# A change to a kernel

A Trainium2 kernel in raw Bass. Each change is traced through the code before it is run; then its result is given, and at the end why.

## The inputs

From the reference program:

~~~python
kernel_name = 'mk_flamingo_gated_d1_seqx_r4_ee90e2'
~~~

The reference program's inputs, by name, type and shape:

~~~text
x: float32 [4, 1024, 256]
ctx_1024: float32 [4, 77, 256]
mask_BxSxS2_ff0: float32 [4, 1024, 77]
g_xattn: float32 [1]
g_ffn: float32 [1]
L0_xattn_Wq: float32 [256, 256]
L0_xattn_Wk: float32 [256, 256]
L0_xattn_Wv: float32 [256, 256]
L0_ffn_P_w: float32 [64, 256]
L0_ffn_U1: float32 [12, 64]
L0_ffn_U2: float32 [12, 64]
L0_ffn_U3: float32 [12, 64]
L0_ffn_W1: float32 [12, 256, 256]
L0_ffn_W2: float32 [12, 256, 256]
L0_ffn_b2: float32 [12, 256]
~~~

## The kernel

This version passes the check below. Parts that the changes do not touch are left out, as marked.

~~~python
from contextlib import ExitStack
import concourse.bass as bass
from concourse import mybir
F32 = mybir.dt.float32
F32R = mybir.dt.float32r
ALU = mybir.AluOpType
ACT = mybir.ActivationFunctionType
AX = mybir.AxisListType
LN_EPS = 1e-5
LOWEST = -3.4028234663852886e38
PICKED = 3.4028234663852886e38
def gated_xattn_and_routed_ffn(nc, x, ctx_t, mask_t, g_xattn, g_ffn, wq, wk_t, wv_t, p_w, u_t, w1_t, w2_t, b2, out):
    P = 128
    B, S, D = x.shape
    SC = mask_t.shape[2]
    L = b2.shape[0]
    KD = D // P
    TILES = B * S // P
    TPB = S // P
    R = 3
    TOPK = 3
    ZW = L + 8 - TOPK
    PAIRS = L // 2
    RING = 4
    STAGES = 6
    ADDR = p_w.shape[0]
    SCALE = 1.0 / float(D) ** 0.5
    BN = nc.vector.BN_STATS_DIM
    assert D == KD * P == 256 and L % 2 == 0 and 2 * D == 512 and S % P == 0
    x_rows = x.rearrange("b (n p) d -> p (b n) d", p=P)
    out_rows = out.rearrange("b (n p) d -> p (b n) d", p=P)
    with ExitStack() as ctx:
        def sb(name, shape, dt=F32):
            return ctx.enter_context(nc.sbuf_tensor(name, shape, dt))
        def ps(name, shape):
            return ctx.enter_context(nc.psum_tensor(name, shape, F32))
        def sem(name):
            return ctx.enter_context(nc.semaphore(name))
        ring = ps("ring", [P, RING, 2 * D])
        turn_ps = ps("turn_ps", [P, 2 * D])
        hturn_ps = ps("hturn_ps", [P, 2 * D])
        att_ps = ps("att_ps", [P, 2 * D])
        bias_ps = ps("bias_ps", [P, 2 * D])
# ... lines 44 to 48 left out
        ctxb = sb("ctxb", [P, KD, B * SC])
        wqb = sb("wqb", [P, KD, D])
        wkb = sb("wkb", [P, KD, D])
        wvb = sb("wvb", [P, KD, D])
        pwb = sb("pwb", [ADDR, D])
        utb = sb("utb", [ADDR, R * L])
        b2b = sb("b2b", [L, D])
        gates = sb("gates", [P, 2])
        tg = sb("tg", [P, 2])
        b2g = sb("b2g", [L, D])
        kt = sb("kt", [P, KD, B * SC])
        qk = sb("qk", [P, KD, B * SC])
        vb = sb("vb", [SC, B, D])
        pu_hi = sb("pu_hi", [P, KD, R * L], F32R)
        pu_lo = sb("pu_lo", [P, KD, R * L], F32R)
        wstage = sb("wstage", [P, STAGES, KD, 2 * D])
        w1_hi = sb("w1_hi", [P, KD, L * D], F32R)
        w1_lo = sb("w1_lo", [P, KD, L * D], F32R)
# ... lines 67 to 78 left out
        inv_sum = sb("inv_sum", [P, 1])
        probs_t = sb("probs_t", [SC, P])
        stats2 = sb("stats2", [P, BN])
        mv2 = sb("mv2", [P, 2])
        var2 = sb("var2", [P, 1])
        rstd2 = sb("rstd2", [P, 1])
        xn2 = sb("xn2", [P, D])
        x2_hi = sb("x2_hi", [P, KD, P], F32R)
        x2_lo = sb("x2_lo", [P, KD, P], F32R)
        z = sb("z", [P, R, ZW])
        top = sb("top", [P, R, 8])
# ... lines 90 to 94 left out
        zsum = sb("zsum", [P, R])
        zinv = sb("zinv", [P, R])
        comb = sb("comb", [P, R, L])
        comb_old = sb("comb_old", [P, R - 1, L])
        acc1 = sb("acc1", [P, 2, D])
        hsum = sb("hsum", [P, D])
        hid = sb("hid", [P, D])
        h_hi = sb("h_hi", [P, KD, P], F32R)
        h_lo = sb("h_lo", [P, KD, P], F32R)
        c3_t = sb("c3_t", [L, P])
        acc2 = sb("acc2", [P, 2, D])
        outb = sb("outb", [P, 1, D])
        qk_in = sem("qk_in")
        wv_in = sem("wv_in")
        gates_in = sem("gates_in")
        route_in = sem("route_in")
        b2_in = sem("b2_in")
# ... lines 112 to 118 left out
        fills_ready = sem("fills_ready")
# ... lines 120 to 125 left out
        qk_ready = sem("qk_ready")
        vb_ready = sem("vb_ready")
        b2g_ready = sem("b2g_ready")
        pu_hi_ready = sem("pu_hi_ready")
        pu_lo_ready = sem("pu_lo_ready")
        w_hi_ready = sem("w_hi_ready")
        w_lo_ready = sem("w_lo_ready")
        t1_done = sem("t1_done")
        scores_done = sem("scores_done")
        pt_done = sem("pt_done")
        pv_done = sem("pv_done")
        t2_done = sem("t2_done")
        z_done = sem("z_done")
        m1_done = sem("m1_done")
        ht_done = sem("ht_done")
        c3t_done = sem("c3t_done")
        bias_done = sem("bias_done")
        m2_done = sem("m2_done")
        xn1t_ready = sem("xn1t_ready")
        probs_ready = sem("probs_ready")
        probst_ready = sem("probst_ready")
        x2hi_ready = sem("x2hi_ready")
        ez_ready = sem("ez_ready")
        hid_ready = sem("hid_ready")
        hhi_ready = sem("hhi_ready")
        c3t_ready = sem("c3t_ready")
        parts1_ready = sem("parts1_ready")
        stats1_ready = sem("stats1_ready")
        xn1_ready = sem("xn1_ready")
        scores_ready = sem("scores_ready")
        inv_ready = sem("inv_ready")
        x1_ready = sem("x1_ready")
        parts2_ready = sem("parts2_ready")
        stats2_ready = sem("stats2_ready")
        xn2_ready = sem("xn2_ready")
        x2lo_ready = sem("x2lo_ready")
# ... lines 162 to 167 left out
        comb_ready = sem("comb_ready")
        comb_old_ready = sem("comb_old_ready")
        c1_done = sem("c1_done")
        hsum_ready = sem("hsum_ready")
        hlo_ready = sem("hlo_ready")
        start2_ready = sem("start2_ready")
        c2_done = sem("c2_done")
        out_ready = sem("out_ready")
        rstd1_ready = sem("rstd1_ready")
        rstd2_ready = sem("rstd2_ready")
        out_stored = sem("out_stored")
        FIRST, SECOND = 2, 4
        REST = (TILES - SECOND) // 4
        block = ctx.enter_context(nc.Block())
        def pair_cols(c):
            return slice((c % PAIRS) * 2 * D, (c % PAIRS + 1) * 2 * D)
        BEFORE = [(-2, True, False, False, False), (-1, True, True, False, False),
                  (0, True, True, True, False), (1, True, True, True, True)]
        AFTER = [(TILES - 2, False, True, True, True), (TILES - 1, False, False, True, True),
                 (TILES, False, False, False, True)]
        LOOP = (2, TILES - 2)
        @block.sync
        def _(sp):
            def load_pair(c):
                src = (w1_t, w2_t)[c // PAIRS].rearrange("(k p) n -> p k n", p=P)[:, :, pair_cols(c)]
                if c >= STAGES:
                    sp.wait_ge(w_lo_ready, c - STAGES + 1)
                sp.dma_start(wstage[:, c % STAGES], src).then_inc(pair_in[c], 16)
            sp.dma_start(ctxb[:, :, :], ctx_t.rearrange("(k p) s -> p k s", p=P)).then_inc(qk_in, 16)
            sp.dma_start(wkb[:, :, :], wk_t.rearrange("(k p) h -> p k h", p=P)).then_inc(qk_in, 16)
            sp.dma_start(xb[:, 0:FIRST, :], x_rows[:, 0:FIRST, :]).then_inc(x_first, 16)
            sp.dma_start(wqb[:, :, :], wq.rearrange("(k p) h -> p k h", p=P)).then_inc(qk_in, 16)
            load_pair(0)
            sp.dma_start(maskb[:, 0:FIRST, :], mask_t[:, 0:FIRST, :]).then_inc(mask_first, 16)
            sp.dma_start(wvb[:, :, :], wv_t.rearrange("(k p) h -> p k h", p=P)).then_inc(wv_in, 16)
            sp.dma_start(gates[:, 0:1], g_xattn.rearrange("(a n) -> a n", a=1).to_broadcast([P, 1])).then_inc(gates_in, 16)
            sp.dma_start(gates[:, 1:2], g_ffn.rearrange("(a n) -> a n", a=1).to_broadcast([P, 1])).then_inc(gates_in, 16)
            load_pair(1)
            sp.dma_start(pwb[:, :], p_w).then_inc(route_in, 16)
            sp.dma_start(utb[:, :], u_t).then_inc(route_in, 16)
            load_pair(2)
            sp.dma_start(b2b[:, :], b2).then_inc(b2_in, 16)
            for c in range(3, PAIRS):
                load_pair(c)
            sp.dma_start(xb[:, FIRST:SECOND, :], x_rows[:, FIRST:SECOND, :]).then_inc(x_second, 16)
            for c in range(PAIRS, 2 * PAIRS):
                load_pair(c)
            sp.dma_start(maskb[:, FIRST:TILES, :], mask_t[:, FIRST:TILES, :]).then_inc(mask_rest, 16)
            for n in range(4):
                part = slice(SECOND + n * REST, SECOND + (n + 1) * REST)
                sp.dma_start(xb[:, part, :], x_rows[:, part, :]).then_inc(x_rest, 16)
            def store(o):
                sp.wait_ge(out_ready, o + 1)
                sp.dma_start(out_rows[:, bass.ds(o, 1), :], outb[:, :, :]).then_inc(out_stored, 16)
            store(0)
            with sp.Fori(1, TILES) as o:
                store(o)
            sp.wait_ge(out_stored, 16 * TILES)
        @block.gpsimd
        def _(pool):
            nc.gpsimd.memset(minus_half[:, :], -0.5).then_inc(fills_ready, 1)
            nc.gpsimd.memset(eps[:, :], LN_EPS).then_inc(fills_ready, 1)
            nc.gpsimd.memset(z[:, :, :], LOWEST).then_inc(fills_ready, 1)
            nc.gpsimd.memset(wanted[:, :, :], LOWEST).then_inc(fills_ready, 1)
            nc.gpsimd.memset(ident[:, :], 0.0).then_inc(fills_ready, 1)
            pool.wait_ge(fills_ready, 5)
            nc.gpsimd.affine_select(out=ident[:, :], in_=ident[:, :], compare_op=ALU.not_equal, fill=1.0,
                                    base=0, pattern=[[-1, P]], channel_multiplier=1).then_inc(ident_ready, 1)
            def rstd(n, stats_ready, mv, var, rs, ready):
                pool.wait_ge(stats_ready, n + 1)
                nc.gpsimd.tensor_tensor(var[:, :], mv[:, 1:2], eps[:, :], ALU.add).then_inc(ready, 1)
                pool.wait_ge(ready, 2 * n + 1)
                nc.gpsimd.tensor_tensor(rs[:, :], var[:, :], minus_half[:, :], ALU.pow).then_inc(ready, 1)
            def first_norm(m):
                rstd(m, stats1_ready, mv1, var1, rstd1, rstd1_ready)
            def second_norm(n):
                rstd(n, stats2_ready, mv2, var2, rstd2, rstd2_ready)
            first_norm(0)
            first_norm(1)
            second_norm(0)
            with pool.Fori(1, TILES - 1) as n:
                first_norm(n + 1)
                second_norm(n)
            second_norm(TILES - 1)
        @block.scalar
        def _(act):
            def gate_values(b):
                act.wait_ge(v_done, b + 1)
                src = ring[0:SC, b, 0:D]
                nc.scalar.activation(vb[:, b, :], src, ACT.Copy, scale=tg[0:SC, 0:1]).then_inc(vb_ready, 1)
            def split_high(c):
                act.wait_ge(pair_in[c], 16)
                src = wstage[:, c % STAGES]
                dst = (w1_hi, w2_hi)[c // PAIRS][:, :, pair_cols(c)]
                gate = 1.0 if c < PAIRS else tg[:, 1:2]
                nc.scalar.activation(dst, src, ACT.Copy, scale=gate).then_inc(w_hi_ready, 1)
            def step(i, norm, attend, first, second):
                n, o = i + 1, i - 1
                def between(values=(), before=(), before2=()):
                    if type(i) is int and i == -1:
                        for b in values:
                            gate_values(b)
                        for c in before:
                            split_high(c)
                    if type(i) is int and i == 0:
                        for c in before2:
                            split_high(c)
                between(before2=(6,))
                if second:
                    act.wait_ge(ht_done, o + 1)
                    nc.scalar.activation(h_hi[:, :, :], hturn_ps[:, 0:D].rearrange("p (k t) -> p k t", k=KD),
                                         ACT.Copy).then_inc(hhi_ready, 1)
                if attend:
                    act.wait_ge(t1_done, n + 1)
                    nc.scalar.activation(xn1_t[:, :, :], turn_ps[:, 0:D].rearrange("p (k t) -> p k t", k=KD),
                                         ACT.Copy).then_inc(xn1t_ready, 1)
                between(values=(0,), before2=(7,))
                if second:
                    act.wait_ge(c3t_done, o + 1)
                    nc.scalar.activation(c3_t[:, :], bias_ps[0:L, 0:P], ACT.Copy).then_inc(c3t_ready, 1)
                if attend:
                    act.wait_ge(scores_ready, 2 * n + 2)
                    nc.scalar.activation(probs[:, :], scores[:, :], ACT.Exp, bias=neg_max[:, 0:1],
                                         accum_out=row_sum[:, 0:1]).then_inc(probs_ready, 1)
                    act.wait_ge(pt_done, n + 1)
                    nc.scalar.activation(probs_t[:, :], turn_ps[0:SC, 0:P], ACT.Copy).then_inc(probst_ready, 1)
                between(values=range(1, B), before=(2, 3), before2=(8, 9, 10, 11))
                if type(i) is int and i == -1:
                    act.wait_ge(pu_done, 1)
                    nc.scalar.activation(pu_hi[:, :, :], bias_ps[:, 0:KD * R * L].rearrange("p (k n) -> p k n", k=KD),
                                         ACT.Copy).then_inc(pu_hi_ready, 1)
                    act.wait_ge(b2_in, 16)
                    nc.scalar.activation(b2g[:, :], b2b[:, :], ACT.Copy, scale=tg[0:L, 1:2]).then_inc(b2g_ready, 1)
                if first:
                    act.wait_ge(hsum_ready, i + 1)
                    nc.scalar.activation(hid[:, :], hsum[:, :], ACT.Gelu).then_inc(hid_ready, 1)
                if attend:
                    act.wait_ge(t2_done, n + 1)
                    nc.scalar.activation(x2_hi[:, :, :], turn_ps[:, 0:D].rearrange("p (k t) -> p k t", k=KD),
                                         ACT.Copy).then_inc(x2hi_ready, 1)
                    between(before=(4, 5))
                    act.wait_ge(zs_ready, n + 1)
                    nc.scalar.activation(ez[:, :, :], zs[:, :, :], ACT.Exp).then_inc(ez_ready, 1)
            act.wait_ge(kt_done, 1)
            for m in range(KD):
                nc.scalar.activation(kt[:, m, :], ring[:, m, 0:B * SC], ACT.Copy).then_inc(kt_ready, 1)
            act.wait_ge(gates_in, 32)
            nc.scalar.activation(tg[:, :], gates[:, :], ACT.Tanh).then_inc(tg_ready, 1)
            act.wait_ge(tg_ready, 1)
            split_high(0)
            act.wait_ge(qk_done, 1)
            for m in range(KD):
                src = (att_ps, hturn_ps)[m][:, 0:B * SC]
                nc.scalar.activation(qk[:, m, :], src, ACT.Copy, scale=SCALE).then_inc(qk_ready, 1)
            split_high(1)
            step(*BEFORE[0])
# ... lines 324 to 331 left out
        def _(dve):
            def split_low(*pairs):
                for c in pairs:
                    dve.wait_ge(w_hi_ready, c + 1)
                    hi = (w1_hi, w2_hi)[c // PAIRS][:, :, pair_cols(c)].bitcast(F32)
                    lo = (w1_lo, w2_lo)[c // PAIRS][:, :, pair_cols(c)]
                    src = wstage[:, c % STAGES]
                    if c < PAIRS:
                        nc.vector.tensor_tensor(lo, src, hi, ALU.subtract).then_inc(w_lo_ready, 1)
                    else:
                        nc.vector.scalar_tensor_tensor(lo, src, tg[:, 1:2], hi, ALU.mult,
                                                       ALU.subtract).then_inc(w_lo_ready, 1)
            def combine1(i, pair, halves=(0, 1)):
                if 0 in halves:
                    dve.wait_ge(m1_done, PAIRS * i + pair + 1)
                for e in (2 * pair + h for h in halves):
                    half = e % 2
                    product = ring[:, pair % RING, half * D:(half + 1) * D]
                    weight = comb[:, 0, e:e + 1]
                    if pair == 0:
                        ins = nc.vector.tensor_scalar(acc1[:, half, :], product, weight, None, ALU.mult)
                    else:
                        dve.wait_ge(c1_done, L * i + e - 1)
                        ins = nc.vector.scalar_tensor_tensor(acc1[:, half, :], product, weight, acc1[:, half, :],
                                                             ALU.mult, ALU.add)
                    ins.then_inc(c1_done, 1)
            def combine2(o, pair, halves=(0, 1)):
                if 0 in halves:
                    dve.wait_ge(m2_done, PAIRS * o + pair + 1)
                for e in (2 * pair + h for h in halves):
                    half = e % 2
                    product = ring[:, (PAIRS + pair) % RING, half * D:(half + 1) * D]
                    weight = comb_old[:, 0, e:e + 1]
                    if e == 1:
                        ins = nc.vector.tensor_scalar(acc2[:, half, :], product, weight, None, ALU.mult)
                    else:
                        if e == 0:
                            dve.wait_ge(start2_ready, o + 1)
                        else:
                            dve.wait_ge(c2_done, L * o + e - 1)
                        ins = nc.vector.scalar_tensor_tensor(acc2[:, half, :], product, weight, acc2[:, half, :],
                                                             ALU.mult, ALU.add)
                    ins.then_inc(c2_done, 1)
            def xtile(t):
                return xb[:, bass.ds(t, 1), :].rearrange("p a d -> p (a d)")
            def step(i, norm, attend, first, second):
                m, n, o = i + 2, i + 1, i - 1
                def one(*halves):
                    if first:
                        combine1(i, *halves)
                def two(*halves):
                    if second:
                        combine2(o, *halves)
                def between(before=(), before2=()):
                    if type(i) is int and i == -1:
                        split_low(*before)
                    if type(i) is int and i == 0:
                        split_low(*before2)
                if first:
                    dve.wait_ge(comb_ready, i + 1)
                one(0)
                if second:
                    dve.wait_ge(hhi_ready, o + 1)
                    nc.vector.tensor_tensor(h_lo[:, :, :], hturn_ps[:, 0:D].rearrange("p (k t) -> p k t", k=KD),
                                            h_hi[:, :, :].bitcast(F32), ALU.subtract).then_inc(hlo_ready, 1)
                one(1)
                if attend:
                    dve.wait_ge(scores_done, n + 1)
                    nc.vector.tensor_tensor(scores[:, :], att_ps[:, 0:SC],
                                            maskb[:, bass.ds(n, 1), :].rearrange("p a s -> p (a s)"),
                                            ALU.add).then_inc(scores_ready, 1)
                one(2, (0,))
                if attend:
                    dve.wait_ge(scores_ready, 2 * n + 1)
                    nc.vector.tensor_reduce(neg_max[:, 0:1], scores[:, :], AX.X, ALU.max,
                                            negate=True).then_inc(scores_ready, 1)
                one(2, (1,))
                between(before=(1,), before2=(6,))
                if norm:
                    nc.vector.bn_stats(stats1[:, :], xtile(m)).then_inc(parts1_ready, 1)
                    dve.wait_ge(parts1_ready, m + 1)
                one(3, (0,))
# ... lines 414 to 416 left out
                if attend:
                    dve.wait_ge(probs_ready, n + 1)
                    nc.vector.reciprocal(inv_sum[:, 0:1], row_sum[:, 0:1]).then_inc(inv_ready, 1)
                between(before2=(7,))
                if second:
                    dve.wait_ge(bias_done, o + 1)
                    nc.vector.tensor_tensor(acc2[:, 0, :], bias_ps[:, D:2 * D], xtile(o),
                                            ALU.add).then_inc(start2_ready, 1)
                one(4)
                if norm:
                    dve.wait_ge(rstd1_ready, 2 * m + 2)
                    nc.vector.tensor_scalar(xn1[:, :], xtile(m), mv1[:, 0:1], rstd1[:, 0:1], ALU.subtract,
                                            ALU.mult).then_inc(xn1_ready, 1)
                if attend:
                    dve.wait_ge(inv_ready, n + 1)
                    dve.wait_ge(pv_done, n + 1)
                    nc.vector.scalar_tensor_tensor(xtile(n), att_ps[:, D:2 * D], inv_sum[:, 0:1], xtile(n),
                                                   ALU.mult, ALU.add).then_inc(x1_ready, 1)
                    dve.wait_ge(x1_ready, n + 1)
                one(5, (0,))
                if attend:
                    nc.vector.bn_stats(stats2[:, :], xtile(n)).then_inc(parts2_ready, 1)
                    dve.wait_ge(parts2_ready, n + 1)
                one(5, (1,))
                if attend:
                    nc.vector.bn_aggr(mv2[:, :], stats2[:, :]).then_inc(stats2_ready, 1)
                if first:
                    dve.wait_ge(c1_done, L * (i + 1))
                    nc.vector.tensor_tensor(hsum[:, :], acc1[:, 0, :], acc1[:, 1, :],
                                            ALU.add).then_inc(hsum_ready, 1)
                two(0, (0,))
                between(before=(2,), before2=(8,))
                if attend:
                    dve.wait_ge(rstd2_ready, 2 * n + 2)
                    nc.vector.tensor_scalar(xn2[:, :], xtile(n), mv2[:, 0:1], rstd2[:, 0:1], ALU.subtract,
                                            ALU.mult).then_inc(xn2_ready, 1)
                two(0, (1,))
                two(1)
                two(2, (0,))
                between(before=(3,), before2=(9,))
                if type(i) is int and i == -1:
                    dve.wait_ge(pu_hi_ready, 1)
                    nc.vector.tensor_tensor(pu_lo[:, :, :], bias_ps[:, 0:KD * R * L].rearrange("p (k n) -> p k n", k=KD),
                                            pu_hi[:, :, :].bitcast(F32), ALU.subtract).then_inc(pu_lo_ready, 1)
                if attend:
                    dve.wait_ge(x2hi_ready, n + 1)
                    nc.vector.tensor_tensor(x2_lo[:, :, :], turn_ps[:, 0:D].rearrange("p (k t) -> p k t", k=KD),
                                            x2_hi[:, :, :].bitcast(F32), ALU.subtract).then_inc(x2lo_ready, 1)
                two(2, (1,))
                two(3, (0,))
                between(before=(4,), before2=(10,))
                if attend:
                    dve.wait_ge(z_done, n + 1)
                    nc.vector.tensor_copy(z[:, :, 0:L], att_ps[:, 128:128 + R * L].rearrange("p (r e) -> p r e", r=R)
                                          ).then_inc(z_read, 1)
                two(3, (1,))
                if attend:
                    dve.wait_ge(fills_ready, 5)
                    dve.wait_ge(z_read, n + 1)
                    for r in range(R):
                        nc.vector.max(top[:, r, :], z[:, r, 0:L]).then_inc(top_ready, 1)
                two(4, (0,))
                between(before=(5,), before2=(11,))
                if attend:
                    dve.wait_ge(top_ready, R * (n + 1))
                    nc.vector.tensor_tensor(zs[:, :, :], z[:, :, 0:L], top[:, :, 0:1].to_broadcast([P, R, L]),
                                            ALU.subtract).then_inc(zs_ready, 1)
                    nc.vector.tensor_copy(wanted[:, :, 0:TOPK], top[:, :, 0:TOPK]).then_inc(wanted_ready, 1)
                two(4, (1,))
                if attend:
                    dve.wait_ge(fills_ready, 5)
                    dve.wait_ge(wanted_ready, n + 1)
                    for r in range(R):
# ... lines 490 to 498 left out
                if attend:
                    dve.wait_ge(weigh_ready, 3 * n + 1)
                    nc.vector.tensor_reduce(zsum[:, :], picked[:, :, :], AX.X, ALU.add).then_inc(weigh_ready, 1)
                if second:
                    dve.wait_ge(c2_done, L * (o + 1))
                    if not (type(o) is int and o == 0):
                        dve.wait_ge(out_stored, 16 * o)
                    nc.vector.tensor_tensor(outb[:, 0, :], acc2[:, 0, :], acc2[:, 1, :],
                                            ALU.add).then_inc(out_ready, 1)
                if first:
                    nc.vector.tensor_copy(comb_old[:, :, :], comb[:, 1:R, :]).then_inc(comb_old_ready, 1)
                if attend:
                    dve.wait_ge(weigh_ready, 3 * n + 2)
                    nc.vector.reciprocal(zinv[:, :], zsum[:, :]).then_inc(weigh_ready, 1)
                if attend:
                    dve.wait_ge(weigh_ready, 3 * n + 3)
                    nc.vector.tensor_tensor(comb[:, :, :], picked[:, :, :],
                                            zinv[:, :].rearrange("p (r a) -> p r a", a=1).to_broadcast([P, R, L]),
                                            ALU.mult).then_inc(comb_ready, 1)
            dve.wait_ge(x_first, 16)
            step(*BEFORE[0])
# ... lines 520 to 533 left out
        def _(pe):
            def values(*batches):
                for b in batches:
                    for k in range(KD):
                        mm = nc.tensor.matmul(ring[0:SC, b, 0:D],
                                              ctxb[:, k, b * SC:(b + 1) * SC], wvb[:, k, :],
                                              start=k == 0, stop=k == KD - 1)
                    mm.then_inc(v_done, 1)
            def turn(dst, src):
                return nc.tensor.transpose(dst, src, ident[0:src.shape[0], 0:src.shape[0]])
            def three_passes(dst, a_hi, a_lo, w_hi, w_lo, cols):
                for k in range(KD):
                    nc.tensor.matmul(dst, a_hi[:, k, :], w_hi[:, k, cols], start=k == 0, stop=False)
                    nc.tensor.matmul(dst, a_hi[:, k, :], w_lo[:, k, cols], start=False, stop=False)
                    mm = nc.tensor.matmul(dst, a_lo[:, k, :], w_hi[:, k, cols], start=False, stop=k == KD - 1)
                return mm
            def mixture1(i, pair, beside_second, settle):
                if pair >= RING:
                    pe.wait_ge(c1_done, L * i + 2 * (pair - RING) + 2)
                elif beside_second:
                    pe.wait_ge(c2_done, L * (i - 2) + 2 * (pair + 2) + 2)
                elif settle:
                    pe.wait_ge(c1_done, L * i)
                three_passes(ring[:, pair % RING, :], x2_hi, x2_lo, w1_hi, w1_lo,
                             slice(2 * pair * D, 2 * (pair + 1) * D)).then_inc(m1_done, 1)
            def mixture2(o, pair, beside_first):
                if pair >= RING:
                    pe.wait_ge(c2_done, L * o + 2 * (pair - RING) + 2)
                elif beside_first:
                    pe.wait_ge(c1_done, L * (o + 1) + 2 * (pair + 2) + 2)
                else:
                    pe.wait_ge(c2_done, L * o)
                three_passes(ring[:, (PAIRS + pair) % RING, :], h_hi, h_lo, w2_hi, w2_lo,
                             slice(2 * pair * D, 2 * (pair + 1) * D)).then_inc(m2_done, 1)
            def step(i, norm, attend, first, second):
                n, o = i + 1, i - 1
                after_first = not (type(i) is int and i < 2)
                def m1(pair):
                    if type(i) is int and i == 0:
                        pe.wait_ge(w_lo_ready, pair + 1)
                    if first:
                        mixture1(i, pair, after_first, type(i) is int and i == 1)
                def m2(pair):
                    if type(i) is int and i == 1:
                        pe.wait_ge(w_lo_ready, PAIRS + pair + 1)
                    if second:
                        mixture2(o, pair, first)
                m1(0)
                if second:
                    pe.wait_ge(hid_ready, o + 1)
                    for k in range(KD):
                        mm = turn(hturn_ps[:, k * P:(k + 1) * P], hid[:, k * P:(k + 1) * P])
                    mm.then_inc(ht_done, 1)
                if attend:
                    pe.wait_ge(xn1_ready, n + 1)
                    for k in range(KD):
                        mm = turn(turn_ps[:, k * P:(k + 1) * P], xn1[:, k * P:(k + 1) * P])
                    mm.then_inc(t1_done, 1)
                if second:
                    pe.wait_ge(comb_old_ready, o + 1)
                    turn(bias_ps[0:L, 0:P], comb_old[:, 1, :]).then_inc(c3t_done, 1)
                m1(1)
                if attend:
                    pe.wait_ge(xn1t_ready, n + 1)
# ... lines 598 to 636 left out
                if attend:
                    pe.wait_ge(xn2_ready, n + 1)
                    for k in range(KD):
                        mm = turn(turn_ps[:, k * P:(k + 1) * P], xn2[:, k * P:(k + 1) * P])
                    mm.then_inc(t2_done, 1)
                m2(2)
                m2(3)
                if attend:
                    if type(i) is int and i == -1:
                        pe.wait_ge(pu_lo_ready, 1)
                    pe.wait_ge(x2lo_ready, n + 1)
                    three_passes(att_ps[:, 128:128 + R * L], x2_hi, x2_lo, pu_hi, pu_lo,
                                 slice(0, R * L)).then_inc(z_done, 1)
                m2(4)
                m2(5)
            pe.wait_ge(qk_in, 48)
            for m in range(KD):
                for k in range(KD):
                    mm = nc.tensor.matmul(ring[:, m, 0:B * SC], wkb[:, k, m * P:(m + 1) * P], ctxb[:, k, :],
                                          start=k == 0, stop=k == KD - 1)
            mm.then_inc(kt_done, 1)
            pe.wait_ge(kt_ready, KD)
            for m in range(KD):
                for k in range(KD):
                    mm = nc.tensor.matmul((att_ps, hturn_ps)[m][:, 0:B * SC], wqb[:, k, m * P:(m + 1) * P],
                                          kt[:, k, :], start=k == 0, stop=k == KD - 1)
            mm.then_inc(qk_done, 1)
            pe.wait_ge(ident_ready, 1)
            pe.wait_ge(qk_ready, KD)
            step(*BEFORE[1])
            pe.wait_ge(b2g_ready, 1)
            pe.wait_ge(vb_ready, B)
            step(*BEFORE[2])
            step(*BEFORE[3])
# ... lines 671 to 674 left out
def kernel(**inputs):
# ... lines 676 to 678 left out
    def turned(a):
        return np.ascontiguousarray(np.asarray(a).T)
    def by_partition(a):
        a = np.asarray(a)
        return np.ascontiguousarray(a.reshape(-1, 128, a.shape[-1]).transpose(1, 0, 2))
# ... lines 684 to 703 left out
    for name, a in arrays.items():
        feeds[f"in_{name}"] = a
        args.append(nc.dram_tensor(f"in_{name}", a.shape, mybir.dt.from_np(a.dtype), kind="ExternalInput").ap())
    out = nc.dram_tensor("out", arrays["x"].shape, F32, kind="ExternalOutput").ap()
# ... lines 708 to 711 left out
~~~

## The check

Each version is built for the chip and then run in the instruction-level simulator with its race detector on. The run must end, and the outputs must be finite and agree with the reference within bounds. A version can fail by a data race, a semaphore race, a deadlock, NaN or inf, wrong values, a read of memory that it has not written, or a refusal by the build. The simulator fills memory that was never written with NaN and refuses most reads of bytes that still belong to an earlier tile. The race detector takes semaphore waits and drains, with what follows from them, as order. Queue order serves between TensorE's matmuls and transposes, except in the row-tile case below; on another engine it does not order a compute instruction's write after an earlier compute instruction's read, whatever the distance. It also counts as data races, when nothing orders them, two engines on one PSUM bank and 32-partition quadrant, reads included; two matmuls from different row tiles of one tiling mode into one bank and quadrant; and two Pool instructions in which different Q7 cores both read or both write the same 16 partitions, the cores being counted from each operand's start partition. A wait on an engine's compute instruction covers its earlier compute instructions. Most reads of SBUF or PSUM bytes last written under another tensor's name are refused, padding included.

## Change 1, to the kernel above

~~~diff
--- before.py
+++ after.py
@@ -23,6 +23,7 @@
     PAIRS = L // 2
     RING = 4
     STAGES = 6
+    Q = 32
     ADDR = p_w.shape[0]
     SCALE = 1.0 / float(D) ** 0.5
     BN = nc.vector.BN_STATS_DIM
@@ -52,15 +53,15 @@
         wvb = sb("wvb", [P, KD, D])
         pwb = sb("pwb", [ADDR, D])
         utb = sb("utb", [ADDR, R * L])
-        b2b = sb("b2b", [L, D])
+        b2b = sb("b2b", [3 * Q, D])
         gates = sb("gates", [P, 2])
         tg = sb("tg", [P, 2])
-        b2g = sb("b2g", [L, D])
+        b2g = sb("b2g", [3 * Q, D], F32R)
+        b2g_tmp = sb("b2g_tmp", [3 * Q, D], F32R)
         kt = sb("kt", [P, KD, B * SC])
         qk = sb("qk", [P, KD, B * SC])
         vb = sb("vb", [SC, B, D])
-        pu_hi = sb("pu_hi", [P, KD, R * L], F32R)
-        pu_lo = sb("pu_lo", [P, KD, R * L], F32R)
+        pu = sb("pu", [P, KD, R * L])
         wstage = sb("wstage", [P, STAGES, KD, 2 * D])
         w1_hi = sb("w1_hi", [P, KD, L * D], F32R)
         w1_lo = sb("w1_lo", [P, KD, L * D], F32R)
@@ -83,6 +84,7 @@
         var2 = sb("var2", [P, 1])
         rstd2 = sb("rstd2", [P, 1])
         xn2 = sb("xn2", [P, D])
+        x2_t = sb("x2_t", [P, KD, P])
         x2_hi = sb("x2_hi", [P, KD, P], F32R)
         x2_lo = sb("x2_lo", [P, KD, P], F32R)
         z = sb("z", [P, R, ZW])
@@ -95,16 +97,18 @@
         zsum = sb("zsum", [P, R])
         zinv = sb("zinv", [P, R])
         comb = sb("comb", [P, R, L])
-        comb_old = sb("comb_old", [P, R - 1, L])
+        comb_old = sb("comb_old", [P, L])
         acc1 = sb("acc1", [P, 2, D])
         hsum = sb("hsum", [P, D])
         hid = sb("hid", [P, D])
         h_hi = sb("h_hi", [P, KD, P], F32R)
         h_lo = sb("h_lo", [P, KD, P], F32R)
-        c3_t = sb("c3_t", [L, P])
+        c3_parts = sb("c3_parts", [P, 3, Q], F32R)
+        c3_t = sb("c3_t", [3 * Q, P], F32R)
         acc2 = sb("acc2", [P, 2, D])
         outb = sb("outb", [P, 1, D])
-        qk_in = sem("qk_in")
+        wk_in = sem("wk_in")
+        wq_in = sem("wq_in")
         wv_in = sem("wv_in")
         gates_in = sem("gates_in")
         route_in = sem("route_in")
@@ -126,8 +130,7 @@
         qk_ready = sem("qk_ready")
         vb_ready = sem("vb_ready")
         b2g_ready = sem("b2g_ready")
-        pu_hi_ready = sem("pu_hi_ready")
-        pu_lo_ready = sem("pu_lo_ready")
+        pu_ready = sem("pu_ready")
         w_hi_ready = sem("w_hi_ready")
         w_lo_ready = sem("w_lo_ready")
         t1_done = sem("t1_done")
@@ -144,10 +147,12 @@
         xn1t_ready = sem("xn1t_ready")
         probs_ready = sem("probs_ready")
         probst_ready = sem("probst_ready")
+        x2t_ready = sem("x2t_ready")
         x2hi_ready = sem("x2hi_ready")
         ez_ready = sem("ez_ready")
         hid_ready = sem("hid_ready")
         hhi_ready = sem("hhi_ready")
+        c3hi_ready = sem("c3hi_ready")
         c3t_ready = sem("c3t_ready")
         parts1_ready = sem("parts1_ready")
         stats1_ready = sem("stats1_ready")
@@ -170,6 +175,8 @@
         c1_done = sem("c1_done")
         hsum_ready = sem("hsum_ready")
         hlo_ready = sem("hlo_ready")
+        c3lo_ready = sem("c3lo_ready")
+        b2glo_ready = sem("b2glo_ready")
         start2_ready = sem("start2_ready")
         c2_done = sem("c2_done")
         out_ready = sem("out_ready")
@@ -186,6 +193,7 @@
         AFTER = [(TILES - 2, False, True, True, True), (TILES - 1, False, False, True, True),
                  (TILES, False, False, False, True)]
         LOOP = (2, TILES - 2)
+        SPREAD = {0: 0, 1: 1, 3: 2, 5: 3, 7: 4, 9: 5}
         @block.sync
         def _(sp):
             def load_pair(c):
@@ -193,10 +201,10 @@
                 if c >= STAGES:
                     sp.wait_ge(w_lo_ready, c - STAGES + 1)
                 sp.dma_start(wstage[:, c % STAGES], src).then_inc(pair_in[c], 16)
-            sp.dma_start(ctxb[:, :, :], ctx_t.rearrange("(k p) s -> p k s", p=P)).then_inc(qk_in, 16)
-            sp.dma_start(wkb[:, :, :], wk_t.rearrange("(k p) h -> p k h", p=P)).then_inc(qk_in, 16)
+            sp.dma_start(ctxb[:, :, :], ctx_t.rearrange("(k p) s -> p k s", p=P)).then_inc(wk_in, 16)
+            sp.dma_start(wkb[:, :, :], wk_t.rearrange("(k p) h -> p k h", p=P)).then_inc(wk_in, 16)
+            sp.dma_start(wqb[:, :, :], wq.rearrange("(k p) h -> p k h", p=P)).then_inc(wq_in, 16)
             sp.dma_start(xb[:, 0:FIRST, :], x_rows[:, 0:FIRST, :]).then_inc(x_first, 16)
-            sp.dma_start(wqb[:, :, :], wq.rearrange("(k p) h -> p k h", p=P)).then_inc(qk_in, 16)
             load_pair(0)
             sp.dma_start(maskb[:, 0:FIRST, :], mask_t[:, 0:FIRST, :]).then_inc(mask_first, 16)
             sp.dma_start(wvb[:, :, :], wv_t.rearrange("(k p) h -> p k h", p=P)).then_inc(wv_in, 16)
@@ -206,7 +214,8 @@
             sp.dma_start(pwb[:, :], p_w).then_inc(route_in, 16)
             sp.dma_start(utb[:, :], u_t).then_inc(route_in, 16)
             load_pair(2)
-            sp.dma_start(b2b[:, :], b2).then_inc(b2_in, 16)
+            for n in range(3):
+                sp.dma_start(b2b[n * Q:n * Q + L, :], b2).then_inc(b2_in, 16)
             for c in range(3, PAIRS):
                 load_pair(c)
             sp.dma_start(xb[:, FIRST:SECOND, :], x_rows[:, FIRST:SECOND, :]).then_inc(x_second, 16)
@@ -230,6 +239,8 @@
             nc.gpsimd.memset(z[:, :, :], LOWEST).then_inc(fills_ready, 1)
             nc.gpsimd.memset(wanted[:, :, :], LOWEST).then_inc(fills_ready, 1)
             nc.gpsimd.memset(ident[:, :], 0.0).then_inc(fills_ready, 1)
+            nc.gpsimd.memset(c3_parts[:, :, :].bitcast(F32), 0.0).then_inc(fills_ready, 1)
+            nc.gpsimd.memset(b2g[:, :].bitcast(F32), 0.0).then_inc(fills_ready, 1)
             pool.wait_ge(fills_ready, 5)
             nc.gpsimd.affine_select(out=ident[:, :], in_=ident[:, :], compare_op=ALU.not_equal, fill=1.0,
                                     base=0, pattern=[[-1, P]], channel_multiplier=1).then_inc(ident_ready, 1)
@@ -255,6 +266,9 @@
                 act.wait_ge(v_done, b + 1)
                 src = ring[0:SC, b, 0:D]
                 nc.scalar.activation(vb[:, b, :], src, ACT.Copy, scale=tg[0:SC, 0:1]).then_inc(vb_ready, 1)
+            def gelu(i):
+                act.wait_ge(hsum_ready, i + 1)
+                nc.scalar.activation(hid[:, :], hsum[:, :], ACT.Gelu).then_inc(hid_ready, 1)
             def split_high(c):
                 act.wait_ge(pair_in[c], 16)
                 src = wstage[:, c % STAGES]
@@ -284,7 +298,7 @@
                 between(values=(0,), before2=(7,))
                 if second:
                     act.wait_ge(c3t_done, o + 1)
-                    nc.scalar.activation(c3_t[:, :], bias_ps[0:L, 0:P], ACT.Copy).then_inc(c3t_ready, 1)
+                    nc.scalar.activation(c3_t[:, :], bias_ps[0:3 * Q, 0:P], ACT.Copy).then_inc(c3t_ready, 1)
                 if attend:
                     act.wait_ge(scores_ready, 2 * n + 2)
                     nc.scalar.activation(probs[:, :], scores[:, :], ACT.Exp, bias=neg_max[:, 0:1],
@@ -294,20 +308,32 @@
                 between(values=range(1, B), before=(2, 3), before2=(8, 9, 10, 11))
                 if type(i) is int and i == -1:
                     act.wait_ge(pu_done, 1)
-                    nc.scalar.activation(pu_hi[:, :, :], bias_ps[:, 0:KD * R * L].rearrange("p (k n) -> p k n", k=KD),
-                                         ACT.Copy).then_inc(pu_hi_ready, 1)
-                    act.wait_ge(b2_in, 16)
-                    nc.scalar.activation(b2g[:, :], b2b[:, :], ACT.Copy, scale=tg[0:L, 1:2]).then_inc(b2g_ready, 1)
+                    nc.scalar.activation(pu[:, :, :], bias_ps[:, 0:KD * R * L].rearrange("p (k n) -> p k n", k=KD),
+                                         ACT.Copy).then_inc(pu_ready, 1)
+                    act.wait_ge(b2_in, 48)
+                    act.wait_ge(fills_ready, 7)
+                    for part, dst in enumerate((b2g, b2g_tmp, b2g)):
+                        rows = slice(part * Q, part * Q + L)
+                        nc.scalar.activation(dst[rows, :], b2b[rows, :], ACT.Copy,
+                                             scale=tg[rows, 1:2]).then_inc(b2g_ready, 1)
                 if first:
-                    act.wait_ge(hsum_ready, i + 1)
-                    nc.scalar.activation(hid[:, :], hsum[:, :], ACT.Gelu).then_inc(hid_ready, 1)
+                    act.wait_ge(comb_ready, i + 1)
+                    nc.scalar.activation(c3_parts[:, 0:2, 0:L], comb[:, 2:3, :].to_broadcast([P, 2, L]),
+                                         ACT.Copy).then_inc(c3hi_ready, 1)
+                alone = type(i) is int and i == 0
+                if first and not alone:
+                    gelu(i)
                 if attend:
                     act.wait_ge(t2_done, n + 1)
+                    nc.scalar.activation(x2_t[:, :, :], turn_ps[:, 0:D].rearrange("p (k t) -> p k t", k=KD),
+                                         ACT.Copy).then_inc(x2t_ready, 1)
                     nc.scalar.activation(x2_hi[:, :, :], turn_ps[:, 0:D].rearrange("p (k t) -> p k t", k=KD),
                                          ACT.Copy).then_inc(x2hi_ready, 1)
                     between(before=(4, 5))
                     act.wait_ge(zs_ready, n + 1)
                     nc.scalar.activation(ez[:, :, :], zs[:, :, :], ACT.Exp).then_inc(ez_ready, 1)
+                if first and alone:
+                    gelu(i)
             act.wait_ge(kt_done, 1)
             for m in range(KD):
                 nc.scalar.activation(kt[:, m, :], ring[:, m, 0:B * SC], ACT.Copy).then_inc(kt_ready, 1)
@@ -361,7 +387,7 @@
                 for e in (2 * pair + h for h in halves):
                     half = e % 2
                     product = ring[:, (PAIRS + pair) % RING, half * D:(half + 1) * D]
-                    weight = comb_old[:, 0, e:e + 1]
+                    weight = comb_old[:, e:e + 1]
                     if e == 1:
                         ins = nc.vector.tensor_scalar(acc2[:, half, :], product, weight, None, ALU.mult)
                     else:
@@ -376,12 +402,22 @@
                 return xb[:, bass.ds(t, 1), :].rearrange("p a d -> p (a d)")
             def step(i, norm, attend, first, second):
                 m, n, o = i + 2, i + 1, i - 1
-                def one(*halves):
-                    if first:
-                        combine1(i, *halves)
-                def two(*halves):
-                    if second:
-                        combine2(o, *halves)
+                alone = type(i) is int and i == 0
+                def one(pair, *halves):
+                    if alone:
+                        if pair in SPREAD:
+                            combine1(i, SPREAD[pair], *halves)
+                    elif first:
+                        combine1(i, pair, *halves)
+                def two(pair, *halves):
+                    if alone:
+                        one(PAIRS + pair, *halves)
+                    elif second:
+                        combine2(o, pair, *halves)
+                def sum1():
+                    dve.wait_ge(c1_done, L * (i + 1))
+                    nc.vector.tensor_tensor(hsum[:, :], acc1[:, 0, :], acc1[:, 1, :],
+                                            ALU.add).then_inc(hsum_ready, 1)
                 def between(before=(), before2=()):
                     if type(i) is int and i == -1:
                         split_low(*before)
@@ -400,12 +436,10 @@
                     nc.vector.tensor_tensor(scores[:, :], att_ps[:, 0:SC],
                                             maskb[:, bass.ds(n, 1), :].rearrange("p a s -> p (a s)"),
                                             ALU.add).then_inc(scores_ready, 1)
-                one(2, (0,))
-                if attend:
                     dve.wait_ge(scores_ready, 2 * n + 1)
                     nc.vector.tensor_reduce(neg_max[:, 0:1], scores[:, :], AX.X, ALU.max,
                                             negate=True).then_inc(scores_ready, 1)
-                one(2, (1,))
+                one(2)
                 between(before=(1,), before2=(6,))
                 if norm:
                     nc.vector.bn_stats(stats1[:, :], xtile(m)).then_inc(parts1_ready, 1)
@@ -423,46 +457,48 @@
                     nc.vector.tensor_tensor(acc2[:, 0, :], bias_ps[:, D:2 * D], xtile(o),
                                             ALU.add).then_inc(start2_ready, 1)
                 one(4)
+                if attend:
+                    dve.wait_ge(inv_ready, n + 1)
+                    dve.wait_ge(pv_done, n + 1)
+                    nc.vector.scalar_tensor_tensor(xtile(n), att_ps[:, D:2 * D], inv_sum[:, 0:1], xtile(n),
+                                                   ALU.mult, ALU.add).then_inc(x1_ready, 1)
                 if norm:
                     dve.wait_ge(rstd1_ready, 2 * m + 2)
                     nc.vector.tensor_scalar(xn1[:, :], xtile(m), mv1[:, 0:1], rstd1[:, 0:1], ALU.subtract,
                                             ALU.mult).then_inc(xn1_ready, 1)
                 if attend:
-                    dve.wait_ge(inv_ready, n + 1)
-                    dve.wait_ge(pv_done, n + 1)
-                    nc.vector.scalar_tensor_tensor(xtile(n), att_ps[:, D:2 * D], inv_sum[:, 0:1], xtile(n),
-                                                   ALU.mult, ALU.add).then_inc(x1_ready, 1)
                     dve.wait_ge(x1_ready, n + 1)
-                one(5, (0,))
+                if first:
+                    dve.wait_ge(c3hi_ready, i + 1)
+                    nc.vector.tensor_tensor(c3_parts[:, 2, 0:L], comb[:, 2, :], c3_parts[:, 0, 0:L].bitcast(F32),
+                                            ALU.subtract).then_inc(c3lo_ready, 1)
                 if attend:
                     nc.vector.bn_stats(stats2[:, :], xtile(n)).then_inc(parts2_ready, 1)
                     dve.wait_ge(parts2_ready, n + 1)
+                one(5, (0,))
+                if attend:
+                    nc.vector.bn_aggr(mv2[:, :], stats2[:, :]).then_inc(stats2_ready, 1)
                 one(5, (1,))
-                if attend:
-                    nc.vector.bn_aggr(mv2[:, :], stats2[:, :]).then_inc(stats2_ready, 1)
-                if first:
-                    dve.wait_ge(c1_done, L * (i + 1))
-                    nc.vector.tensor_tensor(hsum[:, :], acc1[:, 0, :], acc1[:, 1, :],
-                                            ALU.add).then_inc(hsum_ready, 1)
-                two(0, (0,))
-                between(before=(2,), before2=(8,))
+                if first and not alone:
+                    sum1()
                 if attend:
                     dve.wait_ge(rstd2_ready, 2 * n + 2)
                     nc.vector.tensor_scalar(xn2[:, :], xtile(n), mv2[:, 0:1], rstd2[:, 0:1], ALU.subtract,
                                             ALU.mult).then_inc(xn2_ready, 1)
-                two(0, (1,))
+                two(0)
+                between(before=(2,), before2=(8,))
                 two(1)
-                two(2, (0,))
-                between(before=(3,), before2=(9,))
-                if type(i) is int and i == -1:
-                    dve.wait_ge(pu_hi_ready, 1)
-                    nc.vector.tensor_tensor(pu_lo[:, :, :], bias_ps[:, 0:KD * R * L].rearrange("p (k n) -> p k n", k=KD),
-                                            pu_hi[:, :, :].bitcast(F32), ALU.subtract).then_inc(pu_lo_ready, 1)
                 if attend:
                     dve.wait_ge(x2hi_ready, n + 1)
                     nc.vector.tensor_tensor(x2_lo[:, :, :], turn_ps[:, 0:D].rearrange("p (k t) -> p k t", k=KD),
                                             x2_hi[:, :, :].bitcast(F32), ALU.subtract).then_inc(x2lo_ready, 1)
-                two(2, (1,))
+                between(before=(3,), before2=(9,))
+                if type(i) is int and i == -1:
+                    dve.wait_ge(b2g_ready, 3)
+                    nc.vector.scalar_tensor_tensor(b2g[Q:Q + L, :], b2b[Q:Q + L, :], tg[Q:Q + L, 1:2],
+                                                   b2g_tmp[Q:Q + L, :].bitcast(F32), ALU.mult,
+                                                   ALU.subtract).then_inc(b2glo_ready, 1)
+                two(2)
                 two(3, (0,))
                 between(before=(4,), before2=(10,))
                 if attend:
@@ -476,6 +512,8 @@
                     for r in range(R):
                         nc.vector.max(top[:, r, :], z[:, r, 0:L]).then_inc(top_ready, 1)
                 two(4, (0,))
+                if alone:
+                    sum1()
                 between(before=(5,), before2=(11,))
                 if attend:
                     dve.wait_ge(top_ready, R * (n + 1))
@@ -506,7 +544,7 @@
                     nc.vector.tensor_tensor(outb[:, 0, :], acc2[:, 0, :], acc2[:, 1, :],
                                             ALU.add).then_inc(out_ready, 1)
                 if first:
-                    nc.vector.tensor_copy(comb_old[:, :, :], comb[:, 1:R, :]).then_inc(comb_old_ready, 1)
+                    nc.vector.tensor_copy(comb_old[:, :], comb[:, 1, :]).then_inc(comb_old_ready, 1)
                 if attend:
                     dve.wait_ge(weigh_ready, 3 * n + 2)
                     nc.vector.reciprocal(zinv[:, :], zsum[:, :]).then_inc(weigh_ready, 1)
@@ -570,14 +608,21 @@
                 after_first = not (type(i) is int and i < 2)
                 def m1(pair):
                     if type(i) is int and i == 0:
+                        if pair not in SPREAD:
+                            return
+                        pair = SPREAD[pair]
                         pe.wait_ge(w_lo_ready, pair + 1)
                     if first:
                         mixture1(i, pair, after_first, type(i) is int and i == 1)
                 def m2(pair):
+                    if type(i) is int and i == 0:
+                        m1(PAIRS + pair)
                     if type(i) is int and i == 1:
                         pe.wait_ge(w_lo_ready, PAIRS + pair + 1)
                     if second:
                         mixture2(o, pair, first)
+                if first:
+                    pe.wait_ge(x2lo_ready, i + 1)
                 m1(0)
                 if second:
                     pe.wait_ge(hid_ready, o + 1)
@@ -590,8 +635,9 @@
                         mm = turn(turn_ps[:, k * P:(k + 1) * P], xn1[:, k * P:(k + 1) * P])
                     mm.then_inc(t1_done, 1)
                 if second:
-                    pe.wait_ge(comb_old_ready, o + 1)
-                    turn(bias_ps[0:L, 0:P], comb_old[:, 1, :]).then_inc(c3t_done, 1)
+                    pe.wait_ge(c3lo_ready, o + 1)
+                    turn(bias_ps[0:3 * Q, 0:P], c3_parts[:, :, :].rearrange("p n q -> p (n q)").bitcast(F32)
+                         ).then_inc(c3t_done, 1)
                 m1(1)
                 if attend:
                     pe.wait_ge(xn1t_ready, n + 1)
@@ -643,18 +689,21 @@
                 m2(3)
                 if attend:
                     if type(i) is int and i == -1:
-                        pe.wait_ge(pu_lo_ready, 1)
-                    pe.wait_ge(x2lo_ready, n + 1)
-                    three_passes(att_ps[:, 128:128 + R * L], x2_hi, x2_lo, pu_hi, pu_lo,
-                                 slice(0, R * L)).then_inc(z_done, 1)
+                        pe.wait_ge(pu_ready, 1)
+                    pe.wait_ge(x2t_ready, n + 1)
+                    for k in range(KD):
+                        mm = nc.tensor.matmul(att_ps[:, 128:128 + R * L], x2_t[:, k, :], pu[:, k, :],
+                                              start=k == 0, stop=k == KD - 1)
+                    mm.then_inc(z_done, 1)
                 m2(4)
                 m2(5)
-            pe.wait_ge(qk_in, 48)
+            pe.wait_ge(wk_in, 32)
             for m in range(KD):
                 for k in range(KD):
                     mm = nc.tensor.matmul(ring[:, m, 0:B * SC], wkb[:, k, m * P:(m + 1) * P], ctxb[:, k, :],
                                           start=k == 0, stop=k == KD - 1)
             mm.then_inc(kt_done, 1)
+            pe.wait_ge(wq_in, 16)
             pe.wait_ge(kt_ready, KD)
             for m in range(KD):
                 for k in range(KD):
@@ -664,7 +713,7 @@
             pe.wait_ge(ident_ready, 1)
             pe.wait_ge(qk_ready, KD)
             step(*BEFORE[1])
-            pe.wait_ge(b2g_ready, 1)
+            pe.wait_ge(b2glo_ready, 1)
             pe.wait_ge(vb_ready, B)
             step(*BEFORE[2])
             step(*BEFORE[3])
~~~

### Trace

1. Inventory, in diff order.
- `Q = 32`. `b2b`, `b2g` and new `b2g_tmp` have 96 rows, the latter two F32R. `pu` F32 replaces `pu_hi`/`pu_lo`.
- `x2_t` is new. `comb_old` shrinks to [P, L]. `c3_parts` [P, 3, 32] F32R is new, and `c3_t` becomes [96, P] F32R.
- Semaphores: `wk_in`/`wq_in`, `pu_ready`, `x2t_ready`, `c3hi_ready`, `c3lo_ready`, `b2glo_ready`. `SPREAD` is new.
- SP: load order changes and `b2` is loaded three times. Pool: two more memsets.
- ACT: `gelu` becomes a helper and moves to the end of step 0; b2g parts, c3 high parts and the `x2_t` copy are added.
- DVE: `alone` spreads combine1 over step 0 through `one`/`two`; `sum1` moves; x1 goes before xn1; c3 low part and b2g low part are added; `pu_lo` goes.
- PE: `m1`/`m2` use SPREAD at i == 0; the turn reads `c3_parts`; z is a plain F32 product; startup waits change.

2. Startup waits. `wk_in` gets ctx and wk, 32 in all, and PE waits 32. `wq_in` gets 16 and PE waits 16 before it reads `wqb`. `ctxb` is covered by the first wait. Each wait is for a full total, so it closes.

3. Pool fills. There are seven increments now, and `pool.wait_ge(fills_ready, 5)` stays. The fifth memset is `ident`, and all increments come from one engine, so value 5 covers `ident`. DVE's waits for 5 cover `z` and `wanted`, third and fourth. ACT waits 7 before touching `b2g`. Closed.

4. Who fills `b2g`? The zero memset covers 96 rows. ACT writes rows 0..L and 64..64+L, and `b2g_tmp` rows 32..32+L. With L = 12 (SPREAD reaches pair 5) these stay inside their quadrants. `b2b` rows are ready after `b2_in` 48, which is three times 16. DVE waits `b2g_ready` 3, reads only the written rows of `b2b`, `tg` and `b2g_tmp`, and writes `b2g` rows 32..44. PE waits `b2glo_ready` 1, which follows ACT's three through DVE. The parts (hi, lo, hi) meet c3's (hi, hi, lo), which gives hi·hi + hi·lo + lo·hi. Values hold.

5. `c3_parts` over the steps. ACT in step i waits `comb_ready` i+1, then reads `comb[:, 2:3, :]`. DVE overwrites `comb` at the end of step i, after `dve.wait_ge(c3hi_ready, i + 1)`. PE turns tile o = i in step i+1 after `c3lo_ready` o+1. ACT's next write of `c3_parts` in step i+1 comes after `act.wait_ge(c3t_done, o + 1)`, and DVE's follows `c3hi_ready`. The columns L..32 come from the memset, which ACT has waited for. Closed.

6. Does the turn into `bias_ps` lose an order with the removed `comb_old_ready` wait? DVE reads `bias_ps[:, D:2 * D]` in `start2`, which is issued before the c3 low subtract of the same step. `c3lo_ready` therefore covers the previous step's read. ACT's `pu` read of `bias_ps` is covered by `pe.wait_ge(pu_ready, 1)` in step -1. Closed.

7. `x2_t`: ACT writes after `t2_done` n+1; the PE z product of the previous tile was issued before that turn, and PE completes matmuls in program order (the Trainium skill's TensorE page). z waits `x2t_ready` n+1. Closed for `x2_t`.

8. Who still reads `x2_hi` and `x2_lo` when they are rewritten? The writer is ACT:
`act.wait_ge(t2_done, n + 1)` then `nc.scalar.activation(x2_hi[:, :, :], ...)`. In step 0, n = 1, so the wait is for 2. The readers are the `three_passes(ring[...], x2_hi, x2_lo, w1_hi, w1_lo, ...)` of tile 0. ACT has no direct wait on `m1_done`; PE's issue order before the t2 turn can protect these reads.

9. PE in step 0 by hand. `m1(0)` gives pair 0, `m1(1)` pair 1, indices 3 and 5 give pairs 2 and 3. `m2(pair)` calls `m1(PAIRS + pair)`, so index 7 gives pair 4 and index 9 gives pair 5. The printed order at the end of the step is: wait `xn2_ready`, t2 turn with `mm.then_inc(t2_done, 1)`, `m2(2)`, `m2(3)`, z. `m2(2)` is index 8, absent from SPREAD. `m2(3)` is index 9, so `mixture1(0, 5, ...)` is issued after the t2 turn of tile 1. The middle lines of the PE step are left out, but this order is printed.

10. Can another wait hold ACT back? Between step 0's start and the `x2_hi` write ACT waits on `t1_done`, `scores_ready`, `pt_done`, the pair loads 6 to 11, `comb_ready` 1 and `t2_done` 2. Load 11 needs `w_lo_ready` 6, which DVE gives in step -1. None depends on product 5 of tile 0. `gelu(0)`, which would wait for `hsum_ready` and so for `m1_done` 6, is now placed after the write by `if first and alone`. So nothing orders ACT's write of `x2_hi` after PE's pair 5 reads.

11. Same for `x2_lo`. DVE waits `x2hi_ready` 2, then writes `x2_lo`, and only afterwards reaches `two(3, (0,))`, which is index 9 and waits `m1_done` 6. Before it, `two(1)` waits for `m1_done` 5, pair 4. The DVE write is also unordered with pair 5's read of `x2_lo`. PE's waits before pair 5 are `w_lo_ready` 6 and `c1_done` 4, neither of which delays the writers.

12. Could later steps be clean? In step 1 mixture1 uses its plain pair numbers again, m2 serves tile 0 with `h_hi`/`h_lo`, and the pattern is confined to step 0. That does not remove the fault, since step 0 always runs.

13. Does a hang come before it? In step 0 DVE combines pairs 0 to 3 at `one(0)`, `one(1)`, `one(3)`, `one(5)`, and pair 4 at `two(1)`; PE issues index 7 through `m2(1)`. Pair 5 on PE needs `c1_done` 4, long given. ACT's `zs_ready` 2 precedes gelu, and DVE's zs does not need gelu. No cycle appears in the printed lines. Operands: the memsets use an F32 view, the turn uses an F32 view of 96 columns, and the ACT broadcast is an ordinary step-0 read. No refusal follows from them.

14. Forecast: the fault is the read of `x2_hi` and `x2_lo` by tile 0's pair 5 against ACT's and DVE's writes for tile 1. It is missing order on every schedule, and the detector should report it as a data race. Wrong values for pair 5 of tile 0 would be only its consequence.

Verdict before the run: it fails with a data race (chance of passing: 4 in 100).

### Result

The version failed with a data race.

~~~text
RaceCondition: Single-core race (core 0)
WRITE(x2_hi) without proper synchronization with prior op READ(x2_hi) which is PE instruction #68, but this WRITE is only synchronized with PE instructions through #66.
Prior Instruction I-1173 :  PE Matmult out=[dt.float32@ring_set+512:[[2048, 128], [1, 512]]] in=[dt.float32r@w1_lo_set+2560:[[6144, 128], [1, 512]], dt.float32r@x2_hi_set:[[256, 128], [1, 128]]] start_tensor_calc=False stop_tensor_calc=False tile_size=(128, 128) tile_position=(0, 0) 
Current Instruction I-234 : ACT Activation out=[dt.float32r@x2_hi_set:[[256, 128], [1, 256]]] in=[dt.float32@turn_ps_set:[[512, 128], [1, 256]], 0, 1, 0] func=ActivationFunctionType.Copy  update:S[x2hi_ready]++1
~~~

## Trying a fix

Steps 8 to 11 found this race. PE #68 is tile 0's pair 5: column 2560 lies in its 2560..3071. I-234's cover ends at #66, within the t2 turn. ACT needs `m1_done` 6 before `x2_hi`; `x2hi_ready` then orders DVE's `x2_lo` too, keeping `SPREAD`.

~~~diff
--- before.py
+++ after.py
@@ -328,4 +328,6 @@
                     nc.scalar.activation(x2_t[:, :, :], turn_ps[:, 0:D].rearrange("p (k t) -> p k t", k=KD),
                                          ACT.Copy).then_inc(x2t_ready, 1)
+                    if alone:
+                        act.wait_ge(m1_done, PAIRS)
                     nc.scalar.activation(x2_hi[:, :, :], turn_ps[:, 0:D].rearrange("p (k t) -> p k t", k=KD),
                                          ACT.Copy).then_inc(x2hi_ready, 1)
~~~

The sixth `m1_done` follows every pass of tile 0, so both rewrites come after the last reads. PE reaches pair 5 without needing `x2hi_ready`: it needs `w_lo_ready` 6 and `c1_done` 4, both given earlier, and `x2_t` is copied before the new wait. No cycle appears. Later steps keep their old order. The remaining risk is a second fault behind this one, in the F32R bias parts or in left-out lines. Chance of passing: 85 in 100.

The patched version failed with a data race.

~~~text
RaceCondition: Single-core race (core 0)
WRITE(acc2) without proper synchronization with prior op READ(acc2) which is DVE instruction #1725, but this WRITE is only synchronized with DVE instructions through #1724.
Prior Instruction I-1034 : DVE TensorTensor wait:S[out_stored]>=480 out=[dt.float32@outb_set:[[256, 128], [1, 256]]] in=[dt.float32@acc2_set:[[512, 128], [1, 256]], dt.float32@acc2_set+256:[[512, 128], [1, 256]]] op=AluOpType.add  update:S[out_ready]++1
Current Instruction I-1039 : DVE TensorTensor wait:S[bias_done]>=32 out=[dt.float32@acc2_set:[[512, 128], [1, 256]]] in=[dt.float32@bias_ps_set+256:[[512, 128], [1, 256]], dt.float32@xb_set+7936:[[8192, 128], [1, 256]]] op=AluOpType.add  update:S[start2_ready]++1
~~~

### A second try, on top of the first

The first fault is gone; another that it hid now shows. I-1034 is tile 30's `outb` add, since 480 is 16 * 30. I-1039 is tile 31's `start2` in the last step, since `bias_done` is 32 and 7936 is 31 * 256. Both run on DVE. Previously PE's turn waited `comb_old_ready` o+1, a copy issued after that add, and `bias_done` brought this order back. The change put `c3lo_ready` there, which comes before the add. Steps with `first` are saved by `comb_ready`, but step `TILES` has none. For the same reason tile 31's `combine2` reads `comb_old` without a wait for its copy. DVE itself must wait `comb_old_ready` o+1 before `start2`; that covers both, while PE's turn keeps its early start.

~~~diff
--- before.py
+++ after.py
@@ -457,4 +457,5 @@
                 if second:
                     dve.wait_ge(bias_done, o + 1)
+                    dve.wait_ge(comb_old_ready, o + 1)
                     nc.vector.tensor_tensor(acc2[:, 0, :], bias_ps[:, D:2 * D], xtile(o),
                                             ALU.add).then_inc(start2_ready, 1)
~~~

Each step with `first` adds one to `comb_old_ready`, so the previous step has brought it to o+1 and DVE cannot block on its own later work. That copy follows the `outb` add, so the wait covers the reads of `acc2` and the write of `comb_old`. The count serves the loop and the last step alike. What remains is a further hidden order or a value error in the three-part bias product. Chance of passing: 87 in 100.

The patched version passed the check.

The run confirms that both orders are supplied and that no further fault shows in the check; the patched version was not run on a chip. The patch cures both faults and keeps `SPREAD`. It gives up the overlap of the `x2_hi` and `x2_lo` rewrites with pair 5 in step 0. In steps with `first` the `comb_old_ready` wait adds nothing to `comb_ready`. The second try is wrong that tile 31's `combine2` read `comb_old` without a wait for its copy: before its first read `combine2` waits `start2_ready` o+1, and `start2` is issued on DVE after that copy, so the wait covers it. The new wait was needed for `acc2` alone.

## Why change 1 failed

The rule for the first fault is the check's: a wait on an engine's compute instruction covers its earlier compute instructions, not later ones. In the base kernel `gelu` stood before the `x2_hi` write, and its wait on `hsum_ready` implied `c1_done` 12 and so `m1_done` 6.

The second fault rests on another of the check's rules: on DVE, queue order does not order a write after an earlier read. There the base kernel's protection was the chain `comb_old_ready`, PE's turn, `c3t_done`, `c3t_ready` and `bias_done`. The turn and both semaphore waits up to `c3_t` are printed; the bias matmul between `c3t_ready` and `bias_done` likely stands in left-out lines.

A chip would be exposed to the first race too: the Trainium skill's architecture overview says engines run in parallel and unsynchronized access to one memory is a real hazard. Corruption itself was not run. For the second fault the runs show only that the check's rule was broken, not that a chip would give wrong values.

The trace in hindsight. The forecast was right. Steps 9 and 10 decided it, and they hold. The result settles the `x2_hi` race. Step 11's `x2_lo` race was not reported, but follows from the code; in the patched version `x2hi_ready` comes after the sixth `m1_done`, so it is ordered too. Step 9 admits left-out PE lines, though its deciding tail is printed.

Step 6 tested the removed `comb_old_ready` wait only for `bias_ps`. It did not ask what else that wait had ordered through `bias_done`: DVE's reads of `acc2` for `outb` before the rewrite by `start2`. The second run reported the `acc2` race in the last step, and the patched version passes with DVE waiting `comb_old_ready` itself.

To carry over. When matmuls are moved past an instruction whose semaphore releases a rewrite of their operand, check that the writer's wait still covers the last read. When a wait is removed, list every buffer it ordered indirectly, including same-engine write-after-read, and look in particular at steps that lack the other waits.
